# A change to a kernel

A Trainium2 kernel in raw Bass. Each change is traced through the code before it is run; then its result is given, and at the end why.

## The inputs

From the reference program:

~~~python
kernel_name = 'mk_perceiver_d1_seqx_r4_670a15'
~~~

The reference program's inputs, by name, type and shape:

~~~text
x: float32 [4, 256, 256]
ctx_1024: float32 [4, 4096, 256]
L0_xattn_w1_w: float32 [256, 256]
L0_xattn_w1_b: float32 [256]
L0_xattn_w2_w: float32 [256, 512]
L0_xattn_w2_b: float32 [256]
L0_attn_q_w: float32 [256, 256]
L0_attn_q_b: float32 [256]
L0_attn_k_w: float32 [256, 256]
L0_attn_k_b: float32 [256]
L0_attn_v_w: float32 [256, 256]
L0_attn_v_b: float32 [256]
L0_attn_o_w: float32 [256, 256]
L0_attn_o_b: float32 [256]
L0_ffn_gate_w: float32 [8, 256]
L0_ffn_wg: float32 [8, 1024, 256]
L0_ffn_wu: float32 [8, 1024, 256]
L0_ffn_wd: float32 [8, 256, 1024]
~~~

## The kernel

This version passes the check below. Parts that the changes do not touch are left out, as marked.

~~~python
import concourse.bass as bass
from concourse import mybir
from contextlib import ExitStack
F32 = mybir.dt.float32
F32R = mybir.dt.float32r
I32 = mybir.dt.int32
BF16 = mybir.dt.bfloat16
ALU = mybir.AluOpType
ACT = mybir.ActivationFunctionType
X_AXIS = mybir.AxisListType.X
P = 128
BATCH, NTOK, D = 4, 256, 256
KEYS = 4096
TOK = BATCH * NTOK
TILES = TOK // P
TPB = NTOK // P
DUOS = TILES // 2
DC = D // P
KT = KEYS // P
BANK = 512
TPG = BANK // P
# ... lines 22 to 25 left out
HEADS, DH, WIN = 16, 16, 64
HPC = P // DH
SEEN = [P, P + WIN]
KEY0 = [0, P - WIN]
UNITS = [(t, hc) for t in range(2) for hc in range(DC)]
# ... lines 31 to 34 left out
WORK = [(b, u) for b in range(BATCH) for u in range(len(UNITS))]
LOOK = 3
GROUP0 = [sum(GROUPS[v] for _, v in WORK[:n]) for n in range(len(WORK) + 1)]
E, INNER, TOPK = 8, 1024, 2
IC = INNER // P
MAT = D * INNER // P
NMAT = 3
# ... lines 42 to 48 stand in the diff
LOWEST = -3.0e38
MASKED = -1.0e30
FIRST = 1
# ... lines 52 to 57 left out
def perceiver(nc, x, ctx, w1_w, w1_b, w2_w, w2_b, q_w, q_b, k_w, k_b, v_w, v_b, o_w, o_b,
              gate_w, wg, wu, wd, out):
    stack = ExitStack()
    with stack:
        def sb(name, cols, dt=F32):
            return stack.enter_context(nc.sbuf_tensor(name, [P, cols], dt))
# ... lines 64 to 70 stand in the diff
        region_w = sb("region_w", 4 * MAT)
        def cut(region, widths):
            at, parts = 0, []
            for w in widths:
                parts.append(region[:, at:at + w])
                at += w
            assert at <= region.shape[1], (at, region.shape)
            return parts
# ... lines 79 to 91 left out
        x2n_f, pT_f, _, headsT_f = cut(region_s, [TILES * D, 4 * BANK, DC * TOK, DC * TOK])
        pT = pT_f.rearrange("p (r k n) -> p r k n", r=4, k=TPG)
        x2n = x2n_f.rearrange("p (t d) -> p t d", t=TILES)
        v_wide_f, = cut(region_w, [TILES * HEADS * QUAD])
        v_wide = v_wide_f.rearrange("p (t h n) -> p t h n", t=TILES, h=HEADS)
# ... lines 97 to 108 stand in the diff
        xr_t = sb("residual", TILES * D)
        xr = xr_t[:, :].rearrange("p (t d) -> p t d", t=TILES)
        bfT_t = sb("bfT", DC * TOK)
        bfT = bfT_t[:, :].rearrange("p (c n) -> p c n", c=DC)
        def two_parts(name, cols):
            return [stack.enter_context(nc.sbuf_tensor(f"{name}_{part}", [P, cols], F32R)) for part in ("high", "low")]
# ... lines 115 to 124 left out
        kwT = sb("kwT", DC * D)[:, :].rearrange("p (c n) -> p c n", c=DC)
        vwT = sb("vwT", DC * D)[:, :].rearrange("p (c n) -> p c n", c=DC)
# ... lines 127 to 134 stand in the diff
        head_rows = sb("head_rows", HPC)
        side = sb("side_rows", SIDES)
# ... lines 137 to 160 left out
        above_f, ties_f, cmp23_f = cut(region_w[:, 4 * MAT - 2048:4 * MAT], [TILES * E * E] * 2 + [SLOT_TILES * (E - 1)])
        above = above_f.rearrange("p (t e f) -> p t e f", t=TILES, e=E)
        ties = ties_f.rearrange("p (t e f) -> p t e f", t=TILES, e=E)
# ... lines 164 to 181 stand in the diff
        steps = sb("steps", E)
        need = sb("tiles_needed", E)
        first = sb("first_tile", E)
        tileno = sb("tile_numbers", SLOT_TILES)
        owner_f = sb("owner_f", SLOT_TILES)
        owner = sb("owner", SLOT_TILES, I32)
        cmp23 = cmp23_f.rearrange("p (j e) -> p j e", j=SLOT_TILES)
        psum = stack.enter_context(nc.psum_tensor("psum", [P, 8 * BANK], F32))
        bank = [psum[:, n * BANK:(n + 1) * BANK] for n in range(8)]
        consts = sem("consts")
        pool_step = sem("pool_step")
        x_loaded = [sem(f"x_loaded{s}") for s in range(DUOS)]
        b1_loaded, b2_loaded = sem("b1_loaded"), sem("b2_loaded")
        w1_loaded, w2_loaded, small_loaded, biases_loaded = sem("w1_loaded"), sem("w2_loaded"), sem("small_loaded"), sem("biases_loaded")
        zero_stored = sem("zero_stored")
# ... lines 197 to 200 left out
        var_ready, sd_ready, xn_ready = sem("var_ready"), sem("sd_ready"), sem("xn_ready")
# ... lines 202 to 216 left out
        local_done, row_max, less_max, local_exp = sem("local_done"), sem("row_max"), sem("less_max"), sem("local_exp")
        row_sum, inv_ready, normed = sem("row_sum"), sem("inv_ready"), sem("normed")
        local_turned, localT_ready, localpv_done = sem("local_turned"), sem("localT_ready"), sem("localpv_done")
        heads_ready = sem("heads_ready")
        p2c_done = sem("p2c_done")
        p3_done, p3_act = sem("p3_done"), sem("p3_act")
# ... lines 223 to 231 stand in the diff
        xg_turned, xgT_high, xgT_ready = sem("xg_turned"), sem("xgT_high"), sem("xgT_ready")
        high_ready, low_ready = sem("high_ready"), sem("low_ready")
# ... lines 234 to 236 left out
        y_done, y_ready = sem("y_done"), sem("y_ready")
        y_stored = [sem(f"y_stored{n}") for n in range(2)]
# ... lines 239 to 259 left out
        biases = [(vbr[:, :], v_b.rearrange("(a n) -> a n", a=1).broadcast_to([P, D])),
                  (obr[:, :], o_b.rearrange("(a n) -> a n", a=1).broadcast_to([P, D]))]
# ... lines 262 to 268 stand in the diff
            for s in range(DUOS):
                sp.dma_start(xr[:, 2 * s:2 * s + 2, :], x.rearrange("b (t p) d -> p (b t) d", p=P)[:, 2 * s:2 * s + 2, :]).then_inc(x_loaded[s], 16)
            small.insert(1, (b1c[:, :], w1_b.rearrange("(c p) -> p c", p=P)))
            small.insert(3, (b2r[:, :], w2_b.rearrange("(a n) -> a n", a=1).broadcast_to([P, D])))
            with nc.allow_non_contiguous_dma(reason="a small column, once"):
                for (dst, src), loaded in zip(small, [w1_loaded, b1_loaded, w2_loaded, b2_loaded] + [small_loaded] * (len(small) - 4)):
                    sp.dma_start(dst, src).then_inc(loaded, 16)
            def load_ctx(b, n, quarters):
                src = ctx[bass.ds(b, 1)].rearrange("a (p t) d -> p (a t) d", p=P)
                for q in quarters:
                    t = slice(q * KT // 4, (q + 1) * KT // 4)
                    sp.dma_start(ctx_sb[n][:, t, :], src[:, t, :]).then_inc(ctx_loaded[n][q], 16)
            def load_piece(b, k):
# ... lines 282 to 289 left out
                sp.dma_start(dst, src).then_inc(w_loaded[k % 2], 16)
            def store_piece(b, k):
                e = b * EPB + k // NMAT
                m = k % NMAT
                if k == WAITING:
                    sp.wait_ge(waiting_out, b * MATGROUPS + MATGROUPS)
                else:
                    sp.wait_ge(w_out, b * GPB_ACT + (k + 1 - (k > WAITING)) * MATGROUPS + FIRST)
# ... lines 298 to 303 stand in the diff
                for dst, src in biases:
                    sp.dma_start(dst, src).then_inc(biases_loaded, 16)
            def two_batches(i, more):
                for n in range(2):
                    b = i * 2 + n
                    for k in range(PPB):
# ... lines 310 to 312 left out
                        elif n == 0 or more:
                            load_piece(b + 1, k + 2 - PPB)
                        if k < 4 and (n == 0 or more):
                            if k == 0:
                                sp.wait_ge(pv_done, b * PAIRS + FIRST)
                            load_ctx(b + 1, 1 - n, [k])
# ... lines 319 to 368 stand in the diff
                sp.dma_start(y_of[:, t].rearrange("p k d -> p (k d)"),
                             y_dram[t * P * TOPK:(t + 1) * P * TOPK, :].rearrange("(p k) d -> p (k d)", k=TOPK)).then_inc(y_loaded[t], 16)
            for t in range(TILES):
                sp.wait_ge(out_ready, t + 1)
                sp.dma_start(out.rearrange("b (t p) d -> p (b t) d", p=P)[:, t, :], x3n[:, t, :]).then_inc(out_stored, 16)
            sp.wait_ge(out_stored, 16 * TILES)
        @block.gpsimd
        def _(pool):
# ... lines 377 to 384 stand in the diff
            nc.gpsimd.memset(mask[0][:, :], 0.0).then_inc(pool_step, 1)
            nc.gpsimd.memset(mask[1][:, :], 0.0).then_inc(pool_step, 1)
            nc.gpsimd.memset(head_rows[:, :], 1.0).then_inc(pool_step, 1)
            nc.gpsimd.memset(lower_i, 1.0).then_inc(pool_step, 1)
            pool.wait_ge(pool_step, 5)
            nc.gpsimd.affine_select(out=ident[:, :], in_=ident[:, :], compare_op=ALU.not_equal, fill=1.0, base=0,
                                    pattern=[[-1, P]], channel_multiplier=1).then_inc(consts, 1)
            nc.gpsimd.affine_select(out=earlier[:, :], in_=ones[:, :], compare_op=ALU.is_gt, fill=0.0, base=0,
                                    pattern=[[1, P]], channel_multiplier=-1).then_inc(consts, 1)
# ... lines 394 to 400 stand in the diff
                nc.gpsimd.affine_select(out=mask[t][:, :], in_=mask[t][:, :], compare_op=ALU.is_ge, fill=MASKED, base=t * P - KEY0[t],
# ... lines 402 to 408 stand in the diff
            nc.gpsimd.affine_select(out=head_rows[:, :], in_=head_rows[:, :], compare_op=ALU.is_ge, fill=0.0, base=DH - 1,
                                    pattern=[[DH, HPC]], channel_multiplier=-1).then_inc(consts, 1)
            pool.wait_ge(consts, N_CONST)
            nc.gpsimd.tensor_copy(ident_b[:, :], ident[:, :]).then_inc(masks_ready, 1)
            for t in range(TPB):
                nc.gpsimd.tensor_copy(mask_b[t][:, :].rearrange("p (a k) -> p a k", a=SIDES),
                                      mask[t][:, :].rearrange("p (a k) -> p a k", a=1).broadcast_to([P, SIDES, SEEN[t]])).then_inc(masks_ready, 1)
            pool.wait_ge(setup_act, 11)
            with pool.Fori(0, BATCH // 2) as i:
                for n in range(2):
                    b = i * 2 + n
                    if n == 0:
                        pool.wait_ge(scores_done, i * (2 * TPB * CHUNKS) + FIRST)
                        for m in range(2):
                            nc.gpsimd.tensor_copy(bf_hi[:, m], bfT[:, :, bass.ds(i * (2 * NTOK) + m * NTOK, NTOK)]).then_inc(queries_high, 1)
                    for g in range(0, PAIRS, 2):
# ... lines 425 to 430 left out
                        if g == 0 or g >= 4:
                            nc.gpsimd.tensor_tensor(pool_pause[:, g:g + 1], zeros[:, 0:1], zeros[:, 0:1], ALU.add)
# ... lines 433 to 435 left out
            for n in range(2):
                pool.wait_ge(w_stored[n], 16 * E * NMAT // 2 + FIRST)
# ... lines 438 to 477 stand in the diff
                two = slice(2 * s, 2 * s + 2)
                act.wait_ge(var_ready, k * DUOS + s + 1)
                nc.scalar.activation(sd[:, two], mv[:, two, 1], ACT.Sqrt, bias=eps_c[:, :]).then_inc(sd_ready, 1)
            def turned_norm(k, dst, banks, done, at, out):
                deviation(k, 0)
                for s in range(DUOS):
# ... lines 484 to 486 left out
                    copy(dst[:, :, 2 * s * P:(2 * s + 2) * P], bank[banks[s]].rearrange("p (c n) -> p c n", c=DC)).then_inc(out, 1)
            def copy(dst, src):
                return nc.scalar.activation(dst, src, ACT.Copy)
            act.wait_ge(consts, N_CONST)
            nc.scalar.activation(act_pause[:, :], zeros[:, 0:1], ACT.Sqrt)
            turned_norm(0, xnT, range(3, 7), setup_done, 1, setup_act)
            for s, dst in enumerate((w1T, w2T[:, 0:DC, :], w2T[:, DC:2 * DC, :])):
                act.wait_ge(setup_done, DUOS + s + 1)
                copy(dst, bank[s].rearrange("p (c n) -> p c n", c=DC)).then_inc(setup_act, 1)
            act.wait_ge(b1_loaded, 16)
            nc.scalar.activation(b1c[:, :], b1c[:, :], ACT.Copy, scale=float(D) ** -0.5).then_inc(b1_scaled, 1)
            act.wait_ge(b1_scaled, 1)
            for s in range(4):
                act.wait_ge(setup_done, 8 + s)
                kc, half = s // 2, s % 2
                nc.scalar.activation(bfT[:, kc, half * BANK:(half + 1) * BANK], bank[(2, 7, 0, 1)[s]], ACT.Identity,
                                     bias=b1c[:, kc:kc + 1], scale=float(D) ** -0.5).then_inc(setup_act, 1)
            for s, dst in enumerate((qwT, kwT, vwT, owT)):
                act.wait_ge(setup_done, 16 + s)
                copy(dst, bank[(2, 7, 3, 4)[s]].rearrange("p (c n) -> p c n", c=DC)).then_inc(setup_act, 1)
            nc.scalar.activation(act_pause[:, :], zeros[:, 0:1], ACT.Exp)
            with act.Fori(0, BATCH // 2) as i:
                for n in range(2):
                    b = i * 2 + n
                    def expert_out(g):
# ... lines 512 to 515 left out
                        copy(w_turn[k % 2][:, (g % MATGROUPS) * BANK:(g % MATGROUPS + 1) * BANK], bank[4 + g % 2]).then_inc(w_out, 1)
# ... lines 517 to 543 left out
                    for g in range(PAIRS):
                        act.wait_ge(probs_turned, b * PAIRS + g + 1 + FIRST)
                        act.wait_ge(pv_done, b * PAIRS + max(g - 1, 0) + FIRST)
                        copy(pT_hi[:, g % 2], bank[g % 2].rearrange("p (k n) -> p k n", k=PAIR)).then_inc(probsT_high, 1)
# ... lines 548 to 556 left out
            for s in range(4 * DC):
                act.wait_ge(proj_done, s + 1)
                half, c = s // (2 * DC), s % DC
                cols = slice(half * BANK, (half + 1) * BANK)
                if s // DC % 2 == 0:
                    nc.scalar.activation(qT[:, c, cols], bank[(4 + s) % 8], ACT.Identity, bias=qbc[:, c:c + 1]).then_inc(p2_act, 1)
# ... lines 563 to 565 left out
            def local_softmax(n):
                b, u = WORK[n]
                act.wait_ge(less_max, n + 1)
                nc.scalar.activation(seen_local(u), seen_local(u), ACT.Exp, scale=float(DH) ** -0.5).then_inc(local_exp, 1)
            def local_evict(n):
                b, u = WORK[n]
                for g in range(GROUPS[u]):
                    at = GROUP0[n] + g
                    act.wait_ge(local_turned, at + 1)
                    copy(pT[:, at % 4], bank[4 + at % 2].rearrange("p (k n) -> p k n", k=TPG)).then_inc(localT_ready, 1)
            def local_out(n):
                b, u = WORK[n]
                t, hc = UNITS[u]
                act.wait_ge(localpv_done, n + 1)
                copy(headsT[:, hc, b * NTOK + t * P:b * NTOK + (t + 1) * P], bank[6 + n % 2][:, 0:P]).then_inc(heads_ready, 1)
            for n in range(LOOK):
                local_softmax(n)
            for n in range(len(WORK)):
                local_evict(n)
                local_out(n)
# ... lines 586 to 594 stand in the diff
            def group_of(n, g):
# ... lines 596 to 613 stand in the diff
            def tile_hidT(j, n):
                for half in range(2):
                    act.wait_ge(hid_turned, j * 2 + half + 1)
                    copy(hidT[n][:, half * BANK:(half + 1) * BANK], bank[4 + half]).then_inc(hidT_ready, 1)
# ... lines 618 to 629 stand in the diff
            step = [0]
            def then(ins):
                step[0] += 1
                ins.then_inc(dve_step, 1)
                dve.wait_ge(dve_step, step[0])
# ... lines 635 to 642 left out
            def normalise(k, s, dst):
                two = slice(2 * s, 2 * s + 2)
                dve.wait_ge(sd_ready, k * DUOS + s + 1)
                then(nc.vector.reciprocal(rstd[:, two], sd[:, two]))
                for t in range(2 * s, 2 * s + 2):
                    nc.vector.tensor_scalar(dst[:, t, :], xr[:, t, :], mv[:, t, 0:1], rstd[:, t:t + 1],
                                            ALU.subtract, ALU.mult).then_inc(xn_ready, 1)
# ... lines 650 to 657 left out
            for s in range(4):
# ... lines 659 to 663 left out
                nc.vector.tensor_tensor(part, part, b2r[:, :].rearrange("p (a d) -> p a d", a=1).broadcast_to([P, 2, D]),
                                        ALU.add).then_inc(setup_dve, 1)
# ... lines 666 to 744 left out
            def odd_keys(s):
                half, c = s // (2 * DC), s % DC
# ... lines 747 to 766 left out
            def values(s):
                dve.wait_ge(proj_done, 4 * DC + s + 1)
                src = bank[(4 + 4 * DC + s) % 8].rearrange("p (t h d) -> p t h d", t=2, d=DH)
                add = vbr[:, :].rearrange("p (a h d) -> p a h d", a=1, d=DH).broadcast_to([P, 2, HEADS, DH])
# ... lines 771 to 798 left out
            nc.vector.tensor_tensor(ex, lo, over_e(lmax[:, :]), ALU.subtract).then_inc(lm_ready, 1)
# ... lines 800 to 804 left out
            low = lower_i.rearrange("p e f -> p (e f)").rearrange("p (a n) -> p a n", a=1).broadcast_to([P, TILES, E * E])
            then(nc.vector.tensor_tensor(ties.rearrange(flat), ties.rearrange(flat), low, ALU.mult))
            then(nc.vector.tensor_tensor(above.rearrange(flat), above.rearrange(flat), ties.rearrange(flat), ALU.add))
            then(nc.vector.tensor_reduce(place, above, axis=X_AXIS, op=ALU.add))
            nc.vector.tensor_scalar(chosen, place, float(TOPK) - 0.5, None, ALU.is_lt).then_inc(chosen_ready, 1)
            dve.wait_ge(chosen_ready, 1)
            by_tile = chosen.rearrange("p (a f) e -> p a e f", a=1).broadcast_to([P, TILES, E, TILES])
            tile_before = lower_i.rearrange("p t (a f) -> p t a f", a=1).broadcast_to([P, TILES, E, TILES])
# ... lines 813 to 830 stand in the diff
            then(nc.vector.tensor_reduce(need[:, :], ties[:, 0], axis=X_AXIS, op=ALU.add))
            then(nc.vector.tensor_tensor(ties[:, 1], need[:, :].rearrange("p (a f) -> p a f", a=1).broadcast_to([P, E, E]), lower_i, ALU.mult))
            then(nc.vector.tensor_reduce(first[:, :], ties[:, 1], axis=X_AXIS, op=ALU.add))
            then(nc.vector.tensor_scalar(need[:, :], first[:, :], float(P), None, ALU.mult))
# ... lines 835 to 852 stand in the diff
            def low(n, g, count):
                dve.wait_ge(high_ready, count)
                whole = w_up[n].rearrange("p (m c n) -> p m c n", m=2, c=DC)[:, g // 2, :, g % 2 * BANK:(g % 2 + 1) * BANK]
                nc.vector.tensor_tensor(w_lo[:, g % 3], whole, w_hi[:, g % 3].bitcast(F32), ALU.subtract).then_inc(low_ready, 1)
            def tile_hid(j, n):
                for half in range(2):
                    dve.wait_ge(silu_ready, j * 2 + half + 1)
                    dve.wait_ge(u_done, j * 2 + half + 1)
# ... lines 861 to 896 stand in the diff
                then(nc.vector.tensor_tensor(x3n[:, t, :], y_of[:, t, 0, :], y_of[:, t, 1, :], ALU.add))
                nc.vector.tensor_tensor(x3n[:, t, :], x3n[:, t, :], xr[:, t, :], ALU.add).then_inc(out_ready, 1)
        @block.tensor
        def _(pe):
            def turn(dst, src):
                return nc.tensor.transpose(dst, src, ident[0:src.shape[0], 0:src.shape[0]])
            def turn_two(k, s, src, dst):
                pe.wait_ge(xn_ready, k * TILES + 2 * s + 2)
# ... lines 905 to 908 left out
            pe.wait_ge(consts, 1)
            for _ in range(WARM):
                nc.tensor.matmul(bank[7][:, 0:D], zeros[:, 0:P], zeros[:, 0:D], start=True, stop=True)
            pe.wait_ge(consts, N_CONST)
# ... lines 913 to 924 left out
            for s in range(4):
                kc, half = s // 2, s % 2
# ... lines 927 to 1033 left out
            def project(s):
                half, w, hc = s // (2 * DC), (qwT, kwT)[s // DC % 2], s % DC
# ... lines 1036 to 1050 left out
            def local_score(n):
# ... lines 1052 to 1058 left out
                first = b * NTOK + KEY0[t]
# ... lines 1060 to 1117 left out
            pe.wait_ge(heads_ready, len(WORK))
# ... lines 1119 to 1131 left out
            for s in range(DUOS):
                turn_two(2, s, x3n, bank[s]).then_inc(p3_done, 1)
                if s > 0:
                    logits(s - 1)
            last = logits(DUOS - 1)
            last.then_inc(p3_done, 1)
            pe.wait_ge(chosen_ready, 1)
            nc.tensor.matmul(bank[5][:, 0:TILES * E], earlier[:, :], chosen.rearrange("p t e -> p (t e)"), start=True, stop=False)
# ... lines 1140 to 1156 stand in the diff
                        at = (half * TPG + k) * P
                        last = turn(bank[4 + half][:, k * P:(k + 1) * P], hid[n][:, at:at + P])
                    last.then_inc(hid_turned, 1)
            def tile_up(j, n):
                for g in range(2 * DC):
# ... lines 1162 to 1170 stand in the diff
                        parts = ((xgT_lo, w_hi), (xgT_hi, w_lo), (xgT_hi, w_hi))
                        for m, (rows, w) in enumerate(parts):
# ... lines 1173 to 1183 stand in the diff
                        pe.wait_ge(hidT_ready, j * 2 + ic // TPG + 1)
                    at = ic * D
                    last = nc.tensor.matmul(bank[6][:, 0:D], hidT[n][:, ic * P:(ic + 1) * P], w_down[n][:, at:at + D],
                                            start=ic == 0, stop=ic == IC - 1)
                last.then_inc(y_done, 1)
# ... lines 1189 to 1210 stand in the diff
def kernel(**inputs):
    import numpy as np
# ... lines 1213 to 1224 left out
~~~

## The check

Each version is built for the chip and then run in the instruction-level simulator with its race detector on. The run must end, and the outputs must be finite and agree with the reference within bounds. A version can fail by a data race, a semaphore race, a deadlock, NaN or inf, wrong values, a read of memory that it has not written, or a refusal by the build. The simulator fills memory that was never written with NaN and refuses most reads of bytes that still belong to an earlier tile.

## Change 1, to the kernel above

~~~diff
--- before.py
+++ after.py
@@ -42,7 +42,8 @@
 MATGROUPS = MAT // BANK
 SLOT_TILES = (TOK * TOPK + E * (P - 1)) // P
 SLOTS = SLOT_TILES * P
-ROW = D + 2
+SPARE = P // 2
+PICKS = TOPK * TILES
 RESULTS = TOK * TOPK
 WARM = 8
 EPS = 1e-5
@@ -64,7 +65,7 @@
         def sem(name):
             return stack.enter_context(nc.semaphore(name))
         wt_dram = nc.dram_tensor("turned_weights", [E, P, NMAT * MAT], F32).ap()
-        xg_dram = nc.dram_tensor("rows_by_expert", [SLOTS, ROW], F32).ap()
+        x3_dram = nc.dram_tensor("normed_rows", [TOK + SPARE, D], F32).ap()
         y_dram = nc.dram_tensor("results_by_token", [RESULTS + P, D], F32).ap()
         region_a = sb("region_a", 2 * KT * D)
         region_s = sb("region_s", TPB * KEYS)
@@ -97,12 +98,13 @@
         headsT = headsT_f.rearrange("p (c n) -> p c n", c=DC)
         w_up = [region_a[:, n * 2 * MAT:(n + 1) * 2 * MAT] for n in range(2)]
         w_down = [region_a[:, (4 + n) * MAT:(5 + n) * MAT] for n in range(2)]
-        rows0, rows1, x3nT_f = cut(region_s, [TILES * ROW] * 2 + [DC * TOK])
-        rows = [r.rearrange("p (t d) -> p t d", t=TILES) for r in (rows0, rows1)]
-        x3n = rows[0][:, :, 0:D]
+        x3n_f, x3nT_f, place_row_f, place_tile_f = cut(region_s, [TILES * D, DC * TOK, PICKS * P, PICKS * 2 * SLOT_TILES])
+        x3n = x3n_f.rearrange("p (t d) -> p t d", t=TILES)
+        place_row = place_row_f.rearrange("p (i r) -> p i r", i=PICKS)
+        place_tile = place_tile_f.rearrange("p (i v j) -> p i v j", i=PICKS, v=2)
         x3nT = x3nT_f.rearrange("p (c n) -> p c n", c=DC)
         hid = [x3nT_f[:, n * INNER:(n + 1) * INNER] for n in range(2)]
-        xg0, xg1, hidT0, hidT1, yt0, yt1, silu0, silu1 = cut(region_w, [ROW] * 2 + [INNER] * 2 + [D] * 2 + [INNER] * 2)
+        xg0, xg1, hidT0, hidT1, yt0, yt1, silu0, silu1 = cut(region_w, [D] * 2 + [INNER] * 2 + [D] * 2 + [INNER] * 2)
         xg, hidT, yt, silu = [xg0, xg1], [hidT0, hidT1], [yt0, yt1], [silu0, silu1]
         y_f = region_a[:, 0:2 * TILES * D]
         y_of = y_f.rearrange("p (t k d) -> p t k d", k=TOPK, t=TILES)
@@ -127,8 +129,8 @@
         owT = sb("owT", DC * D)[:, :].rearrange("p (c n) -> p c n", c=DC)
         gwT = sb("gwT", DC * E)[:, :].rearrange("p (c e) -> p c e", c=DC)
         ident = sb("ident", P)
-        no_row = sb("no_row", ROW)
-        zeros = no_row[:, 0:D + 1]
+        zeros = sb("zeros", D + 1)[:, :]
+        row_numbers, spare_row, way_base = sb("row_numbers", P), sb("spare_row", 1), sb("way_base", PICKS)
         mask = [sb(f"mask{t}", SEEN[t]) for t in range(TPB)]
         ident_b = sb("ident_bf16", P, BF16)
         mask_b = [sb(f"mask{t}_bf16", SIDES * SEEN[t], BF16) for t in range(TPB)]
@@ -164,18 +166,18 @@
         lower_i = sb("lower_i", E * E)[:, :].rearrange("p (e f) -> p e f", e=E)
         place = sb("place", TILES * E)[:, :].rearrange("p (t e) -> p t e", t=TILES)
         chosen = sb("chosen", TILES * E)[:, :].rearrange("p (t e) -> p t e", t=TILES)
-        nth = [sb(f"choice{n}", TILES * E)[:, :].rearrange("p (t e) -> p t e", t=TILES) for n in range(TOPK)]
+        nth = sb("choices", TOPK * TILES * E)[:, :].rearrange("p (n m) -> p n m", n=TOPK)
         lmax = sb("logit_max", TILES)
         ex = sb("gate_exp", TILES * E)[:, :].rearrange("p (t e) -> p t e", t=TILES)
         gsum = sb("gate_sum", TILES)
         ginv = sb("gate_inv", TILES)
-        picked = [sb(f"picked{n}", TILES * E)[:, :].rearrange("p (t e) -> p t e", t=TILES) for n in range(TOPK)]
-        psel = [sb(f"prob{n}", TILES) for n in range(TOPK)]
-        way = [sb(f"way{n}", 2) for n in range(2)]
-        weight = [sb(f"weight{n}", 1) for n in range(2)]
-        target = [sb(f"target{n}", 1, I32) for n in range(2)]
-        slotf = [sb(f"slotf{n}", TILES) for n in range(TOPK)]
-        slot = [sb(f"slot{n}", TILES, I32) for n in range(TOPK)]
+        picked = sb("picked", TOPK * TILES * E)[:, :].rearrange("p (n m) -> p n m", n=TOPK)
+        psel, prob = sb("prob_raw", PICKS), sb("prob", PICKS)
+        slotf, slot, row_i, tile_i = sb("slotf", PICKS), sb("slot", PICKS, I32), sb("row_i", PICKS, I32), sb("tile_i", PICKS, I32)
+        row_f, tile_f, way_f = sb("row_f", PICKS), sb("tile_f", PICKS), sb("way_f", PICKS)
+        is_tile = sb("is_tile", PICKS * SLOT_TILES)[:, :].rearrange("p (i j) -> p i j", i=PICKS)
+        weight = sb("weights", SLOT_TILES)
+        target, token = sb("targets", SLOT_TILES, I32), sb("tokens", SLOT_TILES, I32)
         before = sb("chosen_before", TILES * E)[:, :].rearrange("p (t e) -> p t e", t=TILES)
         pos = sb("positions", TILES * E)[:, :].rearrange("p (t e) -> p t e", t=TILES)
         csum = sb("chosen_sums", E)
@@ -223,9 +225,8 @@
         lm_ready, gate_exp = sem("lm_ready"), sem("gate_exp_done")
         chosen_ready, counts_done, ranks_done = sem("chosen_ready"), sem("counts_done"), sem("ranks_done")
         sums_ready = sem("sums_ready")
-        rows_ready, probs_written = sem("rows_ready"), sem("probs_written")
-        slots_ready, owner_ready = sem("slots_ready"), sem("owner_ready")
-        scattered = [sem(f"scattered{n}") for n in range(TOPK)]
+        rows_stored, places_ready, inverse_done = sem("rows_stored"), sem("places_ready"), sem("inverse_done")
+        tokens_ready, owner_ready = sem("tokens_ready"), sem("owner_ready")
         up_loaded = [sem(f"up_loaded{n}") for n in range(2)]
         down_loaded = [sem(f"down_loaded{n}") for n in range(2)]
         xg_loaded = [sem(f"xg_loaded{n}") for n in range(2)]
@@ -262,7 +263,7 @@
         for c in range(DC):
             biases.append((gwT[:, c, :], gate_w[:, c * P:(c + 1) * P].rearrange("e p -> p e")))
         biases += [(cols[:, :], b.rearrange("(c p) -> p c", p=P)) for cols, b in ((qbc, q_b), (kbc, k_b))]
-        N_CONST = 12
+        N_CONST = 14
         block = stack.enter_context(nc.Block())
         @block.sync
         def _(sp):
@@ -298,6 +299,8 @@
                 sp.dma_start(wt_dram[bass.ds(e, 1), :, m * MAT:(m + 1) * MAT].rearrange("a p n -> p (a n)"),
                              w_turn[k % 2]).then_inc(w_stored[k % 2], 16)
             load_ctx(0, 0, range(4))
+            sp.wait_ge(consts, 1)
+            sp.dma_start(x3_dram[TOK:TOK + SPARE, :], zeros[0:SPARE, 0:D]).then_inc(zero_stored, 16)
             load_piece(0, 0)
             load_piece(0, 1)
             with nc.allow_non_contiguous_dma(reason="a few small columns, once"):
@@ -319,50 +322,38 @@
             with sp.Fori(0, BATCH // 2 - 1) as i:
                 two_batches(i, True)
             two_batches(BATCH // 2 - 1, False)
-            sp.wait_ge(owner_ready, 1)
             for n in range(2):
                 sp.wait_ge(w_stored[n], 16 * E * NMAT // 2 + FIRST)
             def expert_rows(j):
-                e = sp.value_load(owner[0:1, bass.ds(j, 1)], min_val=0, max_val=E - 1)
+                if j == 0:
+                    return wt_dram[0]
+                e = sp.value_load(owner[0:1, j:j + 1], min_val=0, max_val=E - 1)
                 return wt_dram[bass.ds(e, 1), :, :].rearrange("a p n -> p (a n)")
-            def load_rows(j, n, waits):
-                if waits:
-                    sp.wait_ge(xgT_ready, j - 1)
-                sp.dma_start(xg[n], xg_dram[bass.ds(j * P, P), :]).then_inc(xg_loaded[n], 16)
-            def load_up(j, n, waits):
+            def load_up(j):
+                n = j % 2
                 rows = expert_rows(j)
-                if waits:
+                if j >= 2:
                     sp.wait_ge(low_ready, (j - 1) * 4)
                 sp.dma_start(w_up[n], rows[:, 0:2 * MAT]).then_inc(up_loaded[n], 16)
-            def load_down(j, n, waits):
+            def load_down(j):
+                n = j % 2
                 rows = expert_rows(j)
-                if waits:
+                if j >= 2:
                     sp.wait_ge(y_done, j - 1)
                 sp.dma_start(w_down[n], rows[:, 2 * MAT:3 * MAT]).then_inc(down_loaded[n], 16)
-            load_up(0, 0, False)
-            for n in range(TOPK):
-                sp.wait_ge(scattered[n], 16 * TILES)
-            for n in range(2):
-                load_rows(n, n, False)
-            load_up(1, 1, False)
-            for n in range(2):
-                load_down(n, n, False)
-            load_rows(2, 0, True)
-            load_up(2, 0, True)
-            load_rows(3, 1, True)
-            load_up(3, 1, True)
-            load_down(2, 0, True)
-            with sp.Fori(4, SLOT_TILES - 1, 2) as j2:
-                load_rows(j2, 0, True)
-                load_up(j2, 0, True)
-                load_down(j2 - 1, 1, True)
-                load_rows(j2 + 1, 1, True)
-                load_up(j2 + 1, 1, True)
-                load_down(j2, 0, True)
-            load_rows(SLOT_TILES - 1, 0, True)
-            load_up(SLOT_TILES - 1, 0, True)
-            load_down(SLOT_TILES - 2, 1, True)
-            load_down(SLOT_TILES - 1, 0, True)
+            sp.wait_ge(local_done, len(WORK))
+            load_up(0)
+            for s in range(DUOS):
+                sp.wait_ge(xn_ready, 2 * TILES + 2 * s + 2)
+                sp.dma_start(x3_dram[s * NTOK:(s + 1) * NTOK, :].rearrange("(t p) d -> p t d", p=P),
+                             x3n[:, 2 * s:2 * s + 2, :]).then_inc(rows_stored, 16)
+            load_down(0)
+            sp.wait_ge(owner_ready, 1)
+            load_up(1)
+            for j in range(2, SLOT_TILES):
+                load_up(j)
+                load_down(j - 1)
+            load_down(SLOT_TILES - 1)
             for n in range(2):
                 sp.wait_ge(y_stored[n], 16 * ((SLOT_TILES + 1 - n) // 2))
             for t in range(TILES):
@@ -377,8 +368,12 @@
             for room in rooms:
                 pool.sem_inc(room, FIRST)
             nc.gpsimd.memset(zeros, 0.0).then_inc(consts, 1)
-            nc.gpsimd.iota(no_row[:, D + 1:ROW], pattern=[[0, 1]], base=RESULTS, channel_multiplier=1,
+            nc.gpsimd.iota(spare_row[:, :], pattern=[[0, 1]], base=RESULTS, channel_multiplier=1,
                            allow_small_or_imprecise_dtypes=True).then_inc(consts, 1)
+            nc.gpsimd.iota(row_numbers[:, :], pattern=[[1, P]], base=0, channel_multiplier=0,
+                           allow_small_or_imprecise_dtypes=True).then_inc(consts, 1)
+            nc.gpsimd.iota(way_base[:, :].rearrange("p (n t) -> p n t", n=TOPK), pattern=[[1, TOPK], [P * TOPK, TILES]], base=-RESULTS,
+                           channel_multiplier=TOPK, allow_small_or_imprecise_dtypes=True).then_inc(consts, 1)
             nc.gpsimd.memset(eps_c[:, :], EPS).then_inc(consts, 1)
             nc.gpsimd.memset(ones[:, :], 1.0).then_inc(consts, 1)
             nc.gpsimd.memset(ident[:, :], 0.0).then_inc(pool_step, 1)
@@ -394,7 +389,9 @@
             nc.gpsimd.affine_select(out=lower_i, in_=lower_i, compare_op=ALU.is_gt, fill=0.0, base=0,
                                     pattern=[[1, E], [-1, E]], channel_multiplier=0).then_inc(consts, 1)
             nc.gpsimd.iota(steps[:, :], pattern=[[P, E]], base=0, channel_multiplier=0,
-                           allow_small_or_imprecise_dtypes=True).then_inc(consts, 1)
+                           allow_small_or_imprecise_dtypes=True).then_inc(pool_step, 1)
+            pool.wait_ge(pool_step, 6)
+            nc.gpsimd.memset(steps[:, 0:1], -1.0).then_inc(consts, 1)
             nc.gpsimd.iota(tileno[:, :], pattern=[[1, SLOT_TILES]], base=0, channel_multiplier=0,
                            allow_small_or_imprecise_dtypes=True).then_inc(consts, 1)
             for t in range(TPB):
@@ -402,7 +399,7 @@
                                         pattern=[[-1, SEEN[t]]], channel_multiplier=1).then_inc(pool_step, 1)
             nc.gpsimd.affine_select(out=head_rows[:, :], in_=head_rows[:, :], compare_op=ALU.is_ge, fill=0.0, base=0,
                                     pattern=[[-DH, HPC]], channel_multiplier=1).then_inc(pool_step, 1)
-            pool.wait_ge(pool_step, 8)
+            pool.wait_ge(pool_step, 9)
             for t in range(TPB):
                 nc.gpsimd.affine_select(out=mask[t][:, :], in_=mask[t][:, :], compare_op=ALU.is_ge, fill=MASKED, base=WIN - t * P + KEY0[t],
                                         pattern=[[1, SEEN[t]]], channel_multiplier=-1).then_inc(consts, 1)
@@ -438,40 +435,35 @@
             nc.gpsimd.memset(v_wide_f, 0.0).then_inc(zeroed, 1)
             for hc in range(DC):
                 nc.gpsimd.memset(local[DC + hc][:, :, 0:KEY0[1]], 0.0).then_inc(zeroed, 1)
-            pool.dma_start(xg_dram.rearrange("(t p) d -> p t d", p=P),
-                           no_row[:, :].rearrange("p (a d) -> p a d", a=1).broadcast_to([P, SLOT_TILES, ROW])).then_inc(zero_stored, 16)
             for n, (b, u) in enumerate(WORK):
                 pool.wait_ge(inv_ready, n + 1)
                 nc.gpsimd.tensor_tensor(seen_local(u), seen_local(u), over_keys(hinv[:, u, :], u), ALU.mult).then_inc(normed, 1)
-            pool.wait_ge(localpv_done, len(WORK))
-            for n in range(TOPK):
-                nc.gpsimd.iota(rows[n][:, :, D + 1], pattern=[[P * TOPK, TILES]], base=n, channel_multiplier=TOPK,
-                               allow_small_or_imprecise_dtypes=True).then_inc(rows_ready, 1)
-            pool.wait_ge(rows_ready, TOPK + 2)
-            pool.wait_ge(probs_written, TOPK)
-            pool.wait_ge(zero_stored, 16)
-            for n in range(TOPK):
-                pool.wait_ge(slots_ready, n + 1)
-                for t in range(TILES):
-                    pool.indirect_dma_start(
-                        out=xg_dram, out_offset=bass.IndirectOffsetOnAxis(ap=slot[n][:, t:t + 1], axis=0),
-                        in_=rows[n][:, t, :], in_offset=None).then_inc(scattered[n], 16)
-            def store_results(j, n, before):
+            def gather_rows(j):
+                n = j % 2
+                if j >= 2:
+                    pool.wait_ge(xgT_ready, j - 1)
+                pool.indirect_dma_start(
+                    out=xg[n], out_offset=None,
+                    in_=x3_dram, in_offset=bass.IndirectOffsetOnAxis(ap=token[:, j:j + 1], axis=0)).then_inc(xg_loaded[n], 16)
+            def store_results(j):
+                n = j % 2
                 pool.wait_ge(y_ready, j + 1)
-                if before is not None:
-                    pool.wait_ge(y_stored[1 - n], before)
-                if j is not 0:
+                if j > 0:
+                    pool.wait_ge(y_stored[1 - n], 16 * ((j - 1) // 2 + 1))
                     pool.wait_ge(paused, j)
                 nc.gpsimd.tensor_tensor(pool_pause[:, 0:1], zeros[:, 0:1], zeros[:, 0:1], ALU.add).then_inc(paused, 1)
                 pool.indirect_dma_start(
-                    out=y_dram, out_offset=bass.IndirectOffsetOnAxis(ap=target[n][:, :], axis=0),
+                    out=y_dram, out_offset=bass.IndirectOffsetOnAxis(ap=target[:, j:j + 1], axis=0),
                     in_=yt[n], in_offset=None).then_inc(y_stored[n], 16)
-            store_results(0, 0, None)
-            store_results(1, 1, 16)
-            with pool.Fori(2, SLOT_TILES - 1, 2) as j2:
-                for n in range(2):
-                    store_results(j2 + n, n, j2 * 8 + n * 16)
-            store_results(SLOT_TILES - 1, 0, SLOT_TILES // 2 * 16)
+            pool.wait_ge(rows_stored, 16 * DUOS)
+            pool.wait_ge(zero_stored, 16)
+            pool.wait_ge(tokens_ready, 1)
+            for j in range(3):
+                gather_rows(j)
+            for j in range(SLOT_TILES):
+                store_results(j)
+                if j + 3 < SLOT_TILES:
+                    gather_rows(j + 3)
         @block.scalar
         def _(act):
             def deviation(k, s):
@@ -586,9 +578,6 @@
                 if n + LOOK < len(WORK):
                     local_softmax(n + LOOK)
             turned_norm(2, x3nT, range(DUOS), p3_done, 1, p3_act)
-            for half in range(2):
-                t = slice(half * TPG, (half + 1) * TPG)
-                copy(rows[1][:, t, 0:D], x3n[:, t, :]).then_inc(rows_ready, 1)
             act.wait_ge(lm_ready, 1)
             nc.scalar.activation(ex, ex, ACT.Exp).then_inc(gate_exp, 1)
             nc.scalar.activation(act_pause[:, :], zeros[:, 0:1], ACT.Silu)
@@ -596,18 +585,19 @@
                 return w_up[n].rearrange("p (m c n) -> p m c n", m=2, c=DC)[:, g // 2, :, g % 2 * BANK:(g % 2 + 1) * BANK]
             def high(n, g):
                 copy(w_hi[:, g % 3], group_of(n, g)).then_inc(high_ready, 1)
-            def tile_step(j, n, first=False, last=False):
+            def tile_step(j):
+                n = j % 2
                 act.wait_ge(g_done, j * 2 + 1)
                 high(n, 3)
-                if not first:
+                if j > 0:
                     act.wait_ge(hid_ready, j)
                 nc.scalar.activation(silu[n][:, 0:BANK], bank[0], ACT.Silu).then_inc(silu_ready, 1)
                 act.wait_ge(g_done, j * 2 + 2)
                 nc.scalar.activation(silu[n][:, BANK:INNER], bank[1], ACT.Silu).then_inc(silu_ready, 1)
-                if not first:
+                if j > 0:
                     tile_hidT(j - 1, 1 - n)
-                if not last:
-                    act.wait_ge(up_loaded[1 - n], (j + 1 + n) * 8 + 8 if n else (j + 2) * 8)
+                if j + 1 < SLOT_TILES:
+                    act.wait_ge(up_loaded[1 - n], 16 * ((j + 1) // 2 + 1))
                     act.wait_ge(u_done, j * 2 + 2)
                     for g in range(3):
                         high(1 - n, g)
@@ -618,12 +608,8 @@
             act.wait_ge(up_loaded[0], 16)
             for g in range(3):
                 high(0, g)
-            tile_step(0, 0, first=True)
-            with act.Fori(1, SLOT_TILES - 2, 2) as j2:
-                tile_step(j2, 1)
-                tile_step(j2 + 1, 0)
-            tile_step(SLOT_TILES - 2, 1)
-            tile_step(SLOT_TILES - 1, 0, last=True)
+            for j in range(SLOT_TILES):
+                tile_step(j)
             tile_hidT(SLOT_TILES - 1, 0)
         @block.vector
         def _(dve):
@@ -813,18 +799,18 @@
             then(nc.vector.tensor_tensor(above, by_tile, tile_before, ALU.mult))
             nc.vector.tensor_reduce(before, above, axis=X_AXIS, op=ALU.add)
             nc.vector.tensor_reduce(csum[:, :], chosen.rearrange("p t e -> p e t"), axis=X_AXIS, op=ALU.add).then_inc(sums_ready, 1)
+            flat_place = place.rearrange("p t e -> p (t e)")
+            flat_ex = ex.rearrange("p t e -> p (t e)").rearrange("p (a m) -> p a m", a=1).broadcast_to([P, TOPK, TILES * E])
             for n in range(TOPK):
-                nc.vector.tensor_scalar(nth[n], place, float(n), None, ALU.is_equal)
+                nc.vector.tensor_scalar(nth[:, n], flat_place, float(n), None, ALU.is_equal)
             dve.wait_ge(gate_exp, 1)
             then(nc.vector.tensor_tensor(ex, ex, chosen, ALU.mult))
             nc.vector.tensor_reduce(gsum[:, :], ex, axis=X_AXIS, op=ALU.add)
-            nc.vector.tensor_tensor(picked[0], ex, nth[0], ALU.mult)
-            then(nc.vector.tensor_tensor(picked[1], ex, nth[1], ALU.mult))
+            then(nc.vector.tensor_tensor(picked, flat_ex, nth, ALU.mult))
             nc.vector.reciprocal(ginv[:, :], gsum[:, :])
-            nc.vector.tensor_reduce(psel[0][:, :], picked[0], axis=X_AXIS, op=ALU.add)
-            then(nc.vector.tensor_reduce(psel[1][:, :], picked[1], axis=X_AXIS, op=ALU.add))
-            for n in range(TOPK):
-                nc.vector.tensor_tensor(rows[n][:, :, D], psel[n][:, :], ginv[:, :], ALU.mult).then_inc(probs_written, 1)
+            then(nc.vector.tensor_reduce(psel[:, :], picked.rearrange("p n (t e) -> p (n t) e", e=E), axis=X_AXIS, op=ALU.add))
+            then(nc.vector.tensor_tensor(prob[:, :].rearrange("p (n t) -> p n t", n=TOPK), psel[:, :].rearrange("p (n t) -> p n t", n=TOPK),
+                                         ginv[:, :].rearrange("p (a t) -> p a t", a=1).broadcast_to([P, TOPK, TILES]), ALU.mult))
             dve.wait_ge(counts_done, 1)
             then(nc.vector.tensor_tensor(ties[:, 0], bank[6][:, 0:E].rearrange("p (e a) -> p e a", a=1).broadcast_to([P, E, E]),
                                          steps[:, :].rearrange("p (a k) -> p a k", a=1).broadcast_to([P, E, E]), ALU.is_gt))
@@ -835,18 +821,32 @@
             dve.wait_ge(ranks_done, 1)
             then(nc.vector.tensor_tensor(pos, bank[5][:, 0:TILES * E].rearrange("p (t e) -> p t e", t=TILES),
                                          need[:, :].rearrange("p (a e) -> p a e", a=1).broadcast_to([P, TILES, E]), ALU.add))
-            nc.vector.tensor_tensor(picked[0], pos, nth[0], ALU.mult)
-            then(nc.vector.tensor_tensor(picked[1], pos, nth[1], ALU.mult))
+            flat_pos = pos.rearrange("p t e -> p (t e)").rearrange("p (a m) -> p a m", a=1).broadcast_to([P, TOPK, TILES * E])
+            then(nc.vector.tensor_tensor(picked, flat_pos, nth, ALU.mult))
+            then(nc.vector.tensor_reduce(slotf[:, :], picked.rearrange("p n (t e) -> p (n t) e", e=E), axis=X_AXIS, op=ALU.add))
+            then(nc.vector.tensor_copy(slot[:, :], slotf[:, :]))
+            nc.vector.tensor_scalar(row_i[:, :], slot[:, :], P - 1, None, ALU.bitwise_and)
+            then(nc.vector.tensor_scalar(tile_i[:, :], slot[:, :], P.bit_length() - 1, None, ALU.logical_shift_right))
+            nc.vector.tensor_copy(row_f[:, :], row_i[:, :])
+            then(nc.vector.tensor_copy(tile_f[:, :], tile_i[:, :]))
+            def per_pick(cols, n):
+                return cols.rearrange("p (i a) -> p i a", a=1).broadcast_to([P, PICKS, n])
+            then(nc.vector.tensor_tensor(is_tile, tileno[:, :].rearrange("p (a j) -> p a j", a=1).broadcast_to([P, PICKS, SLOT_TILES]),
+                                         per_pick(tile_f[:, :], SLOT_TILES), ALU.is_equal))
+            nc.vector.tensor_tensor(place_tile[:, :, 0, :], is_tile, per_pick(prob[:, :], SLOT_TILES), ALU.mult)
+            then(nc.vector.tensor_tensor(way_f[:, :], way_base[:, :], row_f[:, :], ALU.subtract))
+            nc.vector.tensor_tensor(place_tile[:, :, 1, :], is_tile, per_pick(way_f[:, :], SLOT_TILES), ALU.mult)
             for n in range(TOPK):
-                then(nc.vector.tensor_reduce(slotf[n][:, :], picked[n], axis=X_AXIS, op=ALU.add))
-                nc.vector.tensor_copy(slot[n][:, :], slotf[n][:, :]).then_inc(slots_ready, 1)
+                half = slice(n * TILES, (n + 1) * TILES)
+                nc.vector.tensor_tensor(place_row[:, half, :], row_numbers[:, :].rearrange("p (a r) -> p a r", a=1).broadcast_to([P, TILES, P]),
+                                        row_f[:, half].rearrange("p (i a) -> p i a", a=1).broadcast_to([P, TILES, P]),
+                                        ALU.is_equal).then_inc(places_ready, 1)
             then(nc.vector.tensor_tensor(cmp23, tileno[:, :].rearrange("p (j a) -> p j a", a=1).broadcast_to([P, SLOT_TILES, E - 1]),
                                          first[:, 1:E].rearrange("p (a e) -> p a e", a=1).broadcast_to([P, SLOT_TILES, E - 1]), ALU.is_ge))
             then(nc.vector.tensor_reduce(owner_f[:, :], cmp23, axis=X_AXIS, op=ALU.add))
             nc.vector.tensor_copy(owner[:, :], owner_f[:, :]).then_inc(owner_ready, 1)
             def tile_xgT(j, n):
                 dve.wait_ge(xg_turned, j + 1)
-                nc.vector.tensor_copy(way[n][:, :], xg[n][:, D:ROW])
                 nc.vector.tensor_copy(xgT_hi[:, n], bank[7][:, 0:DC * P]).then_inc(xgT_high, 1)
                 dve.wait_ge(xgT_high, j + 1)
                 nc.vector.tensor_tensor(xgT_lo[:, n], bank[7][:, 0:DC * P], xgT_hi[:, n].bitcast(F32), ALU.subtract).then_inc(xgT_ready, 1)
@@ -861,36 +861,29 @@
                     cols = slice(half * BANK, (half + 1) * BANK)
                     last = nc.vector.tensor_tensor(hid[n][:, cols], silu[n][:, cols], bank[2 + half], ALU.mult)
                 last.then_inc(hid_ready, 1)
-            def tile_way(j, n, again):
-                if again is not None:
-                    dve.wait_ge(y_stored[n], again)
-                nc.vector.tensor_copy(weight[n][:, :], way[n][:, 0:1])
-                return nc.vector.tensor_copy(target[n][:, :], way[n][:, 1:2])
             def tile_y(j, n):
                 dve.wait_ge(y_done, j + 1)
-                nc.vector.tensor_scalar(yt[n], bank[6][:, 0:D], weight[n][:, 0:1], None, ALU.mult).then_inc(y_ready, 1)
-            def tile_step(j, n, fresh=False, last=False):
-                if j is not 0:
-                    tile_way(j - 1, 1 - n, None if fresh else (j - 2 + n) * 8)
+                if j > 1:
+                    dve.wait_ge(y_stored[n], 16 * (j // 2))
+                nc.vector.tensor_scalar(yt[n], bank[6][:, 0:D], weight[:, j:j + 1], None, ALU.mult).then_inc(y_ready, 1)
+            for g in range(3):
+                low(0, g, g + 1)
+            dve.wait_ge(inverse_done, 1)
+            found = bank[3][:, 0:2 * SLOT_TILES].rearrange("p (v j) -> p v j", v=2)
+            then(nc.vector.tensor_scalar(target[:, :], found[:, 1], spare_row[:, :], None, ALU.add))
+            nc.vector.tensor_scalar(token[:, :], target[:, :], 1, None, ALU.logical_shift_right).then_inc(tokens_ready, 1)
+            nc.vector.tensor_copy(weight[:, :], found[:, 0]).then_inc(tokens_ready, 1)
+            tile_xgT(0, 0)
+            for j in range(SLOT_TILES):
+                n = j % 2
                 low(n, 3, j * 4 + 4)
                 tile_hid(j, n)
-                if not last:
+                if j + 1 < SLOT_TILES:
                     tile_xgT(j + 1, 1 - n)
                     for g in range(3):
                         low(1 - n, g, (j + 1) * 4 + g + 1)
-                if j is not 0:
+                if j > 0:
                     tile_y(j - 1, 1 - n)
-            for g in range(3):
-                low(0, g, g + 1)
-            tile_xgT(0, 0)
-            for j in range(3):
-                tile_step(j, j % 2, fresh=True)
-            with dve.Fori(3, SLOT_TILES - 2, 2) as j2:
-                tile_step(j2, 1)
-                tile_step(j2 + 1, 0)
-            tile_step(SLOT_TILES - 2, 1)
-            tile_step(SLOT_TILES - 1, 0, last=True)
-            then(tile_way(SLOT_TILES - 1, 0, 16 * (SLOT_TILES // 2)))
             tile_y(SLOT_TILES - 1, 0)
             for t in range(TILES):
                 dve.wait_ge(y_loaded[t], 16)
@@ -1140,17 +1133,23 @@
             pe.wait_ge(sums_ready, 1)
             nc.tensor.matmul(bank[6][:, 0:E], ones[:, :], csum[:, :], start=True, stop=True).then_inc(counts_done, 1)
             nc.tensor.matmul(bank[5][:, 0:TILES * E], ones[:, :], before.rearrange("p t e -> p (t e)"), start=False, stop=True).then_inc(ranks_done, 1)
-            pe.wait_ge(slots_ready, 1)
-            def tile_turn(j, n, arrived):
-                pe.wait_ge(xg_loaded[n], arrived)
-                if j is not 0:
+            for n in range(TOPK):
+                pe.wait_ge(places_ready, n + 1)
+                for i in range(n * TILES, (n + 1) * TILES):
+                    last = nc.tensor.matmul(bank[3][:, 0:2 * SLOT_TILES], place_row[:, i, :], place_tile[:, i].rearrange("p v j -> p (v j)"),
+                                            start=i == 0, stop=i == PICKS - 1)
+            last.then_inc(inverse_done, 1)
+            def tile_turn(j):
+                n = j % 2
+                pe.wait_ge(xg_loaded[n], 16 * (j // 2 + 1))
+                if j > 0:
                     pe.wait_ge(xgT_ready, j)
                 for c in range(DC):
                     last = turn(bank[7][:, c * P:(c + 1) * P], xg[n][:, c * P:(c + 1) * P])
                 last.then_inc(xg_turned, 1)
             def turn_hid(j, n):
                 pe.wait_ge(hid_ready, j + 1)
-                if j is not 0:
+                if j > 0:
                     pe.wait_ge(hidT_ready, j * 2)
                 for half in range(2):
                     for k in range(TPG):
@@ -1162,9 +1161,9 @@
                     pe.wait_ge(low_ready, j * 4 + g + 1)
                     if g == 0:
                         pe.wait_ge(xgT_ready, j + 1)
-                        if j is not 0:
+                        if j > 0:
                             pe.wait_ge(silu_ready, j * 2)
-                    elif g == 2 and j is not 0:
+                    elif g == 2 and j > 0:
                         pe.wait_ge(hid_ready, j)
                     for c in range(DC):
                         cols = slice(c * P, (c + 1) * P)
@@ -1173,11 +1172,11 @@
                             last = nc.tensor.matmul(bank[g], rows[:, n, cols], w[:, g % 3, c, :],
                                                     start=c == 0 and m == 0, stop=c == DC - 1 and m == len(parts) - 1)
                     last.then_inc((g_done, u_done)[g // 2], 1)
-                    if g == 1 and j is not 0:
+                    if g == 1 and j > 0:
                         turn_hid(j - 1, 1 - n)
-            def tile_down(j, n, arrived):
-                pe.wait_ge(down_loaded[n], arrived)
-                if j is not 0:
+            def tile_down(j, n):
+                pe.wait_ge(down_loaded[n], 16 * (j // 2 + 1))
+                if j > 0:
                     pe.wait_ge(y_ready, j)
                 for ic in range(IC):
                     if ic % TPG == 0:
@@ -1189,22 +1188,18 @@
             pe.wait_ge(low_ready, 3)
             for _ in range(WARM):
                 nc.tensor.matmul(bank[7][:, 0:D], zeros[:, 0:P], zeros[:, 0:D], start=True, stop=True)
-            tile_turn(0, 0, 16)
-            tile_up(0, 0)
-            tile_turn(1, 1, 16)
-            def two_tiles(j2, more):
-                tile_up(j2, 1)
-                tile_turn(j2 + 1, 0, (j2 + 3) * 8)
-                tile_down(j2 - 1, 0, (j2 + 1) * 8)
-                tile_up(j2 + 1, 0)
-                if more:
-                    tile_turn(j2 + 2, 1, (j2 + 3) * 8)
-                tile_down(j2, 1, (j2 + 1) * 8)
-            with pe.Fori(1, SLOT_TILES - 2, 2) as j2:
-                two_tiles(j2, True)
-            two_tiles(SLOT_TILES - 2, False)
+            tile_turn(0)
+            for j in range(SLOT_TILES):
+                n = j % 2
+                if j == SLOT_TILES - 1:
+                    pe.wait_ge(tokens_ready, 2)
+                tile_up(j, n)
+                if j + 1 < SLOT_TILES:
+                    tile_turn(j + 1)
+                if j > 0:
+                    tile_down(j - 1, 1 - n)
             turn_hid(SLOT_TILES - 1, 0)
-            tile_down(SLOT_TILES - 1, 0, (SLOT_TILES + 1) * 8)
+            tile_down(SLOT_TILES - 1, 0)
 _INS = ["x", "ctx_1024", "L0_xattn_w1_w", "L0_xattn_w1_b", "L0_xattn_w2_w", "L0_xattn_w2_b", "L0_attn_q_w", "L0_attn_q_b",
         "L0_attn_k_w", "L0_attn_k_b", "L0_attn_v_w", "L0_attn_v_b", "L0_attn_o_w", "L0_attn_o_b", "L0_ffn_gate_w",
         "L0_ffn_wg", "L0_ffn_wu", "L0_ffn_wd"]
~~~

### Trace

1. Hunks in order.
- Constants: `SPARE = 64` and `PICKS = 16` replace ROW. SLOT_TILES = 3064 // 128 = 23.
- DRAM: `x3_dram` [1088, 256] replaces `xg_dram`.
- Views: region_s is recut into x3n, x3nT, place_row and place_tile. xg in region_w shrinks to D columns.
- `zeros` becomes its own tensor. row_numbers, spare_row and way_base are added, and the small routing tensors are merged.
- Semaphores: rows_stored, places_ready, inverse_done and tokens_ready come in. rows_ready, probs_written, slots_ready and scattered go. N_CONST becomes 14.
- SP: zero rows stored early, x3n stored, expert 0 prefetched, loops unrolled.
- Pool: new iotas, `steps[:, 0:1] = -1`, a gather instead of scatters.
- ACT: the row copy is removed and the loop unrolled.
- DVE: new placement arithmetic.
- PE: 16 matmuls into bank 3, loop unrolled.

2. Space in the cuts. region_s holds TPB*KEYS = 8192 columns; 2048 + 2048 + 2048 + 16*46 = 6880 fits. region_w uses 512 + 2048 + 512 + 2048 = 5120, below the `above` view at 6144. New tensors grow SBUF by about 2.7 KiB; the total cannot be formed.

3. Pool constants. `N_CONST = 14`: two iotas are added. The steps iota moves to pool_step and its memset takes its consts increment, so 12 + 2 = 14. pool_step: five initial memsets, then steps is the sixth (`wait_ge(pool_step, 6)`), then two masks and head_rows give 9, matching `pool.wait_ge(pool_step, 9)`. The memset of steps waits on its own iota, which the Trainium skill's GPSIMD page asks for only across cores, so that closes. SP's `wait_ge(consts, 1)` is met by the zeros memset, first on the queue.

4. Can forcing one tile per expert exceed 23 tiles? With steps[0] = -1, need = max(1, ceil(c/128)). With z empty experts the bound is floor((2048 + 1016 + z)/128); z is at most 6, giving 3070/128, so 23. Tile 0 is therefore always expert 0, which justifies `return wt_dram[0]`.

5. Inverse arithmetic. way_base = n + 256t + 2p - 2048, and way_f subtracts row r. The matmul over partitions yields way_f at output partition r, column j. Adding `spare_row` = 2048 + r gives 2(128t + p) + n, the row the final y load expects. token = target >> 1 = 128t + p, matching the `(t p) d -> p t d` store of x3n. An empty slot gives 0, target 2048 + r, token 1024 + r//2, at most 1087, inside 1088 rows. Those 64 rows are zeroed by SP. y_dram has 2048 + 128 rows. The weight there is 0. The integers are small and one term per sum is nonzero, so fp32 holds them.

6. Operand legality. place_row[:, i, :] is [128,128] and the moving operand [128,46], both fp32 SBUF; output is 46 columns of one bank, start only at i = 0, stop at i = 15. `target` has one PSUM tensor input and an SBUF scalar. Bitwise ops are int32 to int32. Shapes: psel [P,16] from picked viewed as [P,16,8]; prob from [P,2,8]. These agree.

7. DVE read-after-write. The skill warns that a same-engine read needs a semaphore. nth is followed by `then(ex...)`; gsum by `then(picked...)`; ginv by `then(psel...)`; row_i by `then(tile_i...)`; row_f by `then(tile_f...)`; target by its own `then`. place_tile is finished before place_row on the strict FIFO, so places_ready covers it. weight is read as a pointer scalar in tile_y(0) only after `wait_ge(xgT_high, 1)` and y_done. Closed.

8. Bank 3. Does the inverse collide with ACT's read of bank 3 in turned_norm? logits(3) needs x3nT for s = 3, hence that eviction; logits' body is left out, but chosen_ready comes from all logits. Does tile_up(0) g = 3 overwrite `found` early? It follows the PE wait `xgT_ready, 1`, and DVE issues tile_xgT(0) after the weight copy. Bank 7 warmups touch another bank. Closed.

9. x3n. SP reads after xn_ready 16 + 2s + 2 (18, 20, 22, 24), the same counts as turn_two(2, s). Pool waits rows_stored 64 and zero_stored 16, both totals, before any gather, so shared-semaphore partial counts do not matter. The late DVE write to x3n follows the gathers. place_row and place_tile cover the unnamed view and headsT, whose PE uses precede phase 3.

10. Gather pipeline. gather(2) waits xgT_ready 1, so xg[0] has been turned. xg_loaded[0] waits are 16, 32, ..., and gather(j+2) cannot issue before the wait for gather j has passed. store_results(0) waits y_ready 1, given at DVE j = 1 after tile_xgT(2), whose gather was issued in the first three. gather(3) then waits xgT_ready 2; DVE needs it at j = 2. Middle, j = 10: gather(13) follows y_ready 11, given at DVE j = 11; DVE needs it at j = 12. Last gather is 22 after store 19. No cycle.

11. Stores. store(1) waits y_stored[0] ≥ 16, store(2) y_stored[1] ≥ 16, store(3) y_stored[0] ≥ 32. tile_y(2) waits y_stored[0] ≥ 16 and store(2) follows y_ready 3, so no later increment can help meet it. Duplicate spare rows across tiles are serialised. SP's final waits are 12*16 and 11*16 for 23 stores.

12. Weights. load_up(2) waits low_ready 4, load_up(3) 8, load_down(2) y_done 1. ACT waits `16 * ((j + 1) // 2 + 1)`: j = 0 gives 16 on slot 1, j = 1 gives 32 on slot 0, j = 21 gives 192 for tile 22. Tile_down(0) needs load_down(0), issued before owner_ready. DVE's low(0, 0..2) precedes inverse_done and PE's wait for low_ready 3 follows its inverse matmuls, so neither blocks the other. Closed.

13. Earliest new write: load_up(0) fills region_a[0:4096] after `local_done, len(WORK)`. That is only safe if those columns hold score operands (q, k), not the probabilities or values still in use, and if local_done rises once per unit. The region_a cut and the increment are left out. `less_max, n + 1` and `localpv_done, n + 1` count per unit, which makes once per unit likely. w_up[1] waits for owner_ready and load_down(0] for the phase 3 norms, so only the first 4096 columns are exposed, consistent with a chosen boundary.

14. Unrolling raises value_load calls on SP from about 14 to 44. Whether raw registers suffice is not something the Trainium skill says; it remains an unknown about the build.

15. Weighing: no printed line fails. The riskiest access is load_up(0) into region_a, guarded by `sp.wait_ge(local_done, len(WORK))`; next comes the register count. bank 3 and the gather chain close firmly. The forecast is a pass, with a race at region_a as the main alternative.

Verdict before the run: it passes the check (chance of passing: 71 in 100).

### Result

The version passed the check. It also gave the right result on a Trainium2 chip.

## Why change 1 passed

A near version deadlocked:

~~~text
DeadlockException: Deadlock detected!
simulate(): machine quiescent with 32 timeline(s) still parked — deadlock:
  core 0 I-1378: parked on SemWait { wait: SyncWait { sync_type: semaphore, id: 100, ant_name: Some("consts"), wait_mode: sem_ge_imm, wait_value: Some(15), wait_reg: None }, receive_overhead_ns: 8 }
  core 0 I-2515: parked on SemWait { wait: SyncWait { sync_type: semaphore, id: 127, ant_name: Some("sd_ready"), wait_mode: sem_ge_imm, wait_value: Some(1), wait_reg: None }, receive_overhead_ns: 7 }
[cut]
~~~

From that version to this one:

~~~diff
--- before.py
+++ after.py
@@ -264,5 +264,5 @@
             biases.append((gwT[:, c, :], gate_w[:, c * P:(c + 1) * P].rearrange("e p -> p e")))
         biases += [(cols[:, :], b.rearrange("(c p) -> p c", p=P)) for cols, b in ((qbc, q_b), (kbc, k_b))]
-        N_CONST = 15
+        N_CONST = 14
         block = stack.enter_context(nc.Block())
         @block.sync
~~~

The setup count is what the near version breaks. After the change Pool increments `consts` 14 times: zeros, spare_row, row_numbers, way_base, eps_c, ones, ident, earlier, lower_i, steps, tile_numbers, two masks, head_rows. The two new iotas raise the old 12 to 14. The steps iota now goes to `pool_step`, and its memset takes over the increment on `consts`. Hence `N_CONST = 14` equals what is issued, and `pool.wait_ge(pool_step, 9)` equals 5 + 1 + 2 + 1.

The near version differs only in `N_CONST = 15`. No fifteenth increment exists, so `wait_ge(consts, N_CONST)` on ScalarE, Pool and TensorE can never pass. The message shows I-1378 parked on `consts` with value 15. It also shows I-2515 parked on `sd_ready` 1, likely the VectorE wait in `normalise`: ScalarE produces `sd_ready` only after its own `act.wait_ge(consts, N_CONST)`. The rule comes from the code and the message: a greater-or-equal wait needs increments that add up to at least its value. The near version on a chip: not run.

The trace in hindsight. The forecast was right. Step 3 decided it: it recounted `pool_step` to 9 and `consts` to 14, and the latter is the count the near version gets wrong. One figure is false. Step 2 says "about 2.7 KiB"; the printed declarations add a net 669 four-byte columns, 2676 bytes, which is 2.6 KiB, with no effect on the verdict. Step 13 rested on left-out lines, the `region_a` cut and the `local_done` increment, and used "likely" for the latter. Step 14 left the register count open at 44 value loads. The pass settles that the build accepts those loads and that the simulator found no race in that early load.

To carry over. When a change adds setup instructions or moves an increment to another semaphore, recount every increment of each semaphore involved and compare with the constant its waits use.
